# A change to a kernel

A Trainium2 kernel in raw Bass. Each change is traced through the code before it is run; then its result is given, and at the end why.

## The inputs

From the reference program:

~~~python
kernel_name = 'mk_gnn_ffn_d2_gnn_r8_3bb911'
~~~

The reference program's inputs, by name, type and shape:

~~~text
x: float32 [12500, 256]
src: int32 [212500]
dst: int32 [212500]
edge_weight: float32 [212500]
L0_gnn_W1: float32 [256, 64]
L0_gnn_b1: float32 [64]
L0_gnn_W2: float32 [64, 32]
L0_gnn_b2: float32 [32]
L0_gnn_Wd1: float32 [32, 64]
L0_gnn_bd1: float32 [64]
L0_gnn_Wd2: float32 [64, 256]
L0_gnn_bd2: float32 [256]
L0_ffn_sW1: float32 [256, 256]
L0_ffn_sb1: float32 [256]
L0_ffn_sW2: float32 [256, 128]
L0_ffn_sb2: float32 [128]
L0_ffn_sW3: float32 [128, 256]
L0_ffn_sb3: float32 [256]
L0_ffn_eW1: float32 [4, 256, 128]
L0_ffn_eb1: float32 [4, 128]
L0_ffn_eW2: float32 [4, 128, 64]
L0_ffn_eb2: float32 [4, 64]
L0_ffn_eW3: float32 [4, 64, 256]
L0_ffn_eb3: float32 [4, 256]
L0_ffn_gW: float32 [256, 4]
L0_ffn_gb: float32 [4]
L1_gnn_W: float32 [256, 256]
L1_gnn_attn_l: float32 [8, 32]
L1_gnn_attn_r: float32 [8, 32]
L1_ffn_attention_mask: float32 [8, 1, 1, 512]
L1_ffn_wr: float32 [256, 1]
L1_ffn_br: float32 [1]
L1_ffn_w1: float32 [256, 1024]
L1_ffn_b1: float32 [1024]
L1_ffn_w2: float32 [1024, 256]
L1_ffn_b2: float32 [256]
~~~

## The kernel

This version passes the check below. Parts that the changes do not touch are left out, as marked.

~~~python
import numpy as np
import concourse.bass as bass
from concourse import mybir
from contextlib import ExitStack
F32, BF16, I32 = mybir.dt.float32, mybir.dt.bfloat16, mybir.dt.int32
ALU, ACT, AX = mybir.AluOpType, mybir.ActivationFunctionType, mybir.AxisListType
P = 128
N, D = 12500, 256
E = 212500
TILES = -(-E // P)
TB = -(-TILES // P)
GW = 4
WIN = -(-N // P)
GROUPS = -(-WIN // GW)
W = GROUPS * GW
NP = W * P
SECT = 8
UNROLL = 4 * SECT
BLOCKS = -(-(TILES + WIN - 1) // UNROLL)
STEPS = BLOCKS * UNROLL
QUAD = 4
WBITS = 7
assert W <= 1 << WBITS
SLOTS = 1 << WBITS
LANES = 64
SB = -(-STEPS // P)
SP = SB * P
assert (STEPS - 1) - (TILES - 1) < W
LEAST = GW - 1
GATHERS = -(-(STEPS - LEAST * (GROUPS - 1)) // SECT) * SECT
assert (TILES - 1) + W == STEPS and SLOTS >= LEAST * GROUPS + 2 * SECT and SLOTS % LANES == 0
QUADS = STEPS // QUAD
# ... lines 33 to 38 stand in the diff
HID = 4 * D
TOP = N // 2 - 1
PICKED = -(-TOP // P)
RN = D + 1
RW = HEADS * (HD + 1) + HEADS
EPS = 1e-5
FAR = 1 << 20
NEG = -1e38
ds = bass.ds
class Own:
    def __init__(self, eng, sem):
        self.eng, self.sem, self.base, self.k = eng, sem, 0, 0
    def did(self, ins):
        ins.then_inc(self.sem, 1)
        self.k += 1
    def wait(self, back=0):
        self.eng.wait_ge(self.sem, self.base + self.k - back)
    def then(self, ins):
        self.did(ins)
        self.wait()
    def start(self):
        return self.base + self.k
    def turn(self, start, it, per):
        self.base, self.k = start + it * per, 0
# ... lines 63 to 65 left out
def over_groups(eng, body):
    with eng.Fori(0, GROUPS // 2) as gg:
        for h in range(2):
            body(gg * 2 + h, h)
    body(GROUPS - 1, 0)
# ... lines 71 to 78 left out
class Phase:
# ... lines 80 to 88 left out
    def sb(self, name, shape, dt=F32):
        return self.stack.enter_context(self.nc.sbuf_tensor(f"{self.name}_{name}", shape, dt))
    def ps(self, name, shape, dt=F32):
        return self.stack.enter_context(self.nc.psum_tensor(f"{self.name}_{name}", shape, dt))
    def sem(self, name):
        self.sems.append(self.nc.alloc_semaphore(f"{self.name}_{name}"))
        return self.sems[-1]
    def block(self):
        return self.stack.enter_context(self.nc.Block())
def bcast(ap, dims):
    return ap.to_broadcast(dims)
def constants(nc, K):
    with Phase(nc, "const") as ph:
        made, fixed = ph.sem("made"), ph.sem("fixed")
        tmp = ph.sb("tmp", [P, P])
        block = ph.block()
        @block.gpsimd
        def _(pool):
            pool.memset(K.ident[:, :], 0.0).then_inc(made, 1)
            pool.iota(K.iota[:, :], [[1, P]], base=0, channel_multiplier=0,
                      allow_small_or_imprecise_dtypes=True).then_inc(made, 1)
            pool.iota(K.real[:, :], [[P, W]], base=0, channel_multiplier=1,
                      allow_small_or_imprecise_dtypes=True).then_inc(made, 1)
            pool.iota(K.ncol[:, :], [[1, 1]], base=0, channel_multiplier=-1,
                      allow_small_or_imprecise_dtypes=True).then_inc(made, 1)
            pool.wait_ge(made, 4)
            pool.affine_select(out=K.ident[:, :], in_=K.ident[:, :], compare_op=ALU.not_equal, fill=1.0, base=0,
                               pattern=[[-1, P]], channel_multiplier=1).then_inc(made, 1)
        @block.vector
        def _(dve):
            dve.memset(K.ones[:, :], 1.0)
            dve.memset(K.onesb[:, :], 1.0)
            dve.memset(K.eps[:, :], EPS)
            dve.wait_ge(made, 5)
            dve.tensor_copy(K.iotab[:, :], K.iota[:, :])
            dve.tensor_scalar(K.real[:, :], K.real[:, :], float(N), None, ALU.is_lt)
def schedule(nc, K, src, dst, ew):
    G = GROUPS
    with Phase(nc, "sch") as ph:
# ... lines 128 to 140 left out
        first, until, jump, gat, gat_until, tile_jump, back_jump, number = (
            ph.sb(x, [G, 1]) for x in ("first", "until", "jump", "gat", "gat_until", "tile_jump", "back_jump", "number"))
# ... lines 143 to 163 left out
        padded, loaded = ph.sem("padded"), ph.sem("loaded")
        iotas, chain = ph.sem("iotas"), ph.sem("chain")
        et_ready, et_stored = ph.sem("et_ready"), ph.sem("et_stored")
        cmp_done, row_done, col_done = ph.sem("cmp_done"), ph.sem("row_done"), ph.sem("col_done")
        tile_ready, gathered = ph.sem("tile_ready"), ph.sem("gathered")
# ... lines 169 to 175 left out
        block = ph.block()
# ... lines 177 to 375 left out
        def _(act):
            for i in range(SB):
                act.wait_ge(tp_done, i + 1)
                src_t = tp[i % 3][:, :].rearrange("p (a s) -> p a s", a=3)
                act.activation(K.edges[:, :, i * P:(i + 1) * P], src_t[:, 0:2, :], ACT.Copy)
                act.activation(K.ew[:, i * P:(i + 1) * P], src_t[:, 2, :], ACT.Copy).then_inc(tp_free, 1)
            for k, bs in enumerate(thirds):
                act.wait_ge(src_turned, k + 1)
                act.activation(K.srct[:, bs[0] * P:(bs[-1] + 1) * P], tp[k % 3][:, 0:len(bs) * P], ACT.Copy
                               ).then_inc(src_kept, 1)
def gate(eng, token):
    eng.sem_inc(token, 1)
# ... lines 388 to 401 left out
def first_table(nc, K, x, w1):
    LO, HI, CHUNK, BLK = 4, 32, 64, 4
    PARTS, SLOTS_X, CHUNKS, LAG, EARLY = 3, 4, 5, 2, 3
# ... lines 405 to 411 left out
    PER = P * BLK // CHUNK
# ... lines 413 to 421 left out
    with Phase(nc, "t1") as ph:
        wt = ph.sb("wt", [P, 2, CH1])
# ... lines 424 to 443 left out
        pm = [ph.ps(f"pm{i}", [P, GW, CH1]) for i in range(2)]
# ... lines 445 to 452 left out
        block = ph.block()
        @block.sync
        def _(sp):
            def rows(g):
                slot = g % SLOTS_X
# ... lines 458 to 479 left out
            table = K.t1.rearrange("(w p) c -> p w c", p=P)
# ... lines 481 to 487 left out
        def _(pool):
            pool.memset(blank[:, :], 0.0).then_inc(blanked, 1)
            pool.wait_ge(normed, last - SLOTS_X + 1)
            pool.memset(xg[last % SLOTS_X][:, :, :], 0.0).then_inc(zeroed, 1)
        @block.vector
        def _(dve):
# ... lines 494 to 522 left out
            def stats(g):
                slot = g % SLOTS_X
# ... lines 525 to 567 left out
        def _(pe):
            def sums(u):
# ... lines 570 to 622 left out
            pe.wait_ge(evicted, GROUPS)
# ... lines 624 to 629 left out
        def _(act):
# ... lines 631 to 635 left out
            def sums_kept(u):
                n = steps_in_set(u)
                half_sets = CHUNK // n // 2
                for half in range(2):
                    use, at = use_of(u, half), first_set(u) + half * half_sets
                    act.wait_ge(pd_done, use + 1)
                    sums = pd[use % 2][:, 0:half_sets * n * PARTS * LO].rearrange("q (j k a) -> q j k a", k=n,
# ... lines 643 to 649 left out
            def turn_kept(c):
# ... lines 651 to 653 left out
                act.activation(partT[:, c, 0:n, :, :].rearrange("p k x l -> p l (k x)"), turned_part[:, :, 0:n * HI],
                               ACT.Copy).then_inc(pd_free, 1)
            def columns(g):
                act.wait_ge(turned, g + 1)
                if g >= 2:
                    act.wait_ge(mm_done, g - 1)
                act.activation(xt[g % 2][:, :, :], px[g % 2][:, :, :], ACT.Copy).then_inc(kept, 1)
            def evict(g):
                act.wait_ge(mm_done, g + 1)
                act.activation(K.acc1[:, windows(g), :], pm[g % 2][:, :, :], ACT.Copy).then_inc(evicted, 1)
            ordered_by_set(placeq, K.edges[:, 1, :]).then_inc(ordered, 1)
# ... lines 665 to 667 left out
            for g in range(GROUPS):
# ... lines 669 to 680 left out
                if g >= 2:
                    act.wait_ge(turned, g - 1)
                for i in range(GW):
                    w = g * GW + i
                    ins = act.activation(xn[g % 2][:, i, :], xg[g % SLOTS_X][:, i, :], ACT.Identity,
                                         bias=K.nmr[:, w:w + 1], scale=K.rs[:, w:w + 1])
# ... lines 687 to 696 left out
def gather_rows(pool, K, rows, table, gathered, arrived, mm_done, taken):
    counted = [arrived_by(q * QUAD + QUAD - 1) for q in range(QUADS)]
    for j in range(0, GATHERS, SECT):
        free = j + SECT - SLOTS + LEAST * GROUPS
        if free > 0:
            pool.wait_ge(mm_done, free)
        if j >= LANES:
            pool.wait_ge(arrived, 1 + next(q for q in range(QUADS) if counted[q] >= j + SECT - LANES))
        pool.sem_inc(taken, 1)
        for k in range(j, j + SECT):
            pool.indirect_dma_start(out=rows[:, k % SLOTS, :], out_offset=None, in_=table,
                                    in_offset=bass.IndirectOffsetOnAxis(ap=K.srct[:, k:k + 1], axis=0)
                                    ).then_inc(gathered[k % LANES], 16)
def rows_arrived(sp, q, gathered, arrived):
    for k in range(arrived_by(q * QUAD - 1) if q else 0, arrived_by(q * QUAD + QUAD - 1)):
        sp.wait_ge(gathered[k % LANES], 16 * (k // LANES + 1))
    sp.sem_inc(arrived, 1)
def unpack(nc, word, top):
    return [nc.s_assert_within((word >> (WBITS * i)) & ((1 << WBITS) - 1), 0, top,
                               skip_runtime_bounds_check_because="seven bits of the word")
            for i in range(QUAD)]
def quad_windows(eng, K, quad):
    return unpack(eng.bass, eng.value_load(K.wpack[0:1, ds(quad, 1)]), W - 1)
# ... lines 720 to 737 stand in the diff
            def ones_of(section, half, lap):
                act.wait_ge(stored[half], lap * 16 + 16)
                for k in range(SECT):
                    ins = act.activation(hot[:, half, k, :], K.iota[:, :], ACT.Abs,
                                         bias=K.edges[:, 1, ds(section * SECT + k, 1)], scale=-1.0)
                ins.then_inc(apart, 1)
                act.wait_ge(apart, section + 1)
                act.activation(hot[:, half, :, :], hot[:, half, :, :], ACT.Relu, bias=K.ones[:, 0:1], scale=-1.0
                               ).then_inc(made, 1)
# ... lines 747 to 764 stand in the diff
                rows_arrived(sp, q, gathered, arrived)
                sp.wait_ge(sel_ready, q + 1)
                sp.dma_start(K.selw[q], sel[:, q % RING * QUAD:(q % RING + 1) * QUAD, :].rearrange("p i n -> p (i n)")
                             ).then_inc(sel_stored[q % RING], 16)
            for q in range(RING):
# ... lines 770 to 883 stand in the diff
    R = L1 + 1 + PAIRS
    BANKS, PARTS = 3, 3
    G5 = NE + 1
    ROWS = PARTS * PARTS * G5
    WC, H1 = D + 2 * HEADS, HD + 1
    C = CH2
    with Phase(nc, "nod") as ph:
        rows = ph.sb("rows", [P, SLOTS, C])
        sel = ph.sb("sel", [P, RING * QUAD, P])
        dw1, db1 = ph.sb("dw1", [P, GW, CH1]), ph.sb("db1", [CH1, 1])
        dw2, db2 = ph.sb("dw2", [P, D]), ph.sb("db2", [P, 1])
        u = ph.sb("u", [P, GW, CH2])
# ... lines 896 to 930 left out
        at = ph.sb("at", [P, 2, D])
        pr = ph.sb("pr", [P, 2, D])
        ft = ph.sb("ft", [P, GW, RW])
        pm = [ph.ps(f"pm{i}", [P, QUAD, C]) for i in range(2)]
        px = ph.ps("px", [P, 2, GW * P])
        big = ph.ps("big", [P, GW, 512])
        po = big[:, 1:3, :].rearrange("p b (h c) -> p (b h) c", c=D)
        ring = [big[:, i, :] for i in (1, 2, 0)]
        pd = big[0:CH1, 0, :]
        pt, pg = big[:, 3, 0:P], big[:, 3, :]
        gathered = [ph.sem(f"gathered{k}") for k in range(LANES)]
        sel_loaded = [ph.sem(f"sel_loaded{q}") for q in range(RING)]
        (taken, mm_done, added, arrived, loaded, zeroed, prepared, spread_set, parted, stacked, chain, passed) = (
            ph.sem(x) for x in ("taken mm_done added arrived loaded zeroed prepared spread_set parted stacked chain "
                                "passed").split())
        (scaled, latent_turned, z_kept, d_done, d_kept, o_done, sig_done, x_loaded, x_stored, settled, rooted, ready,
         normed, turned, xt_kept) = (
            ph.sem(x) for x in ("scaled latent_turned z_kept d_done d_kept o_done sig_done x_loaded x_stored settled "
                                "rooted ready normed turned xt_kept").split())
        (ring_done, ring_kept, lg_done, shifted, exped, gated, exped2, weighed, g5_done, g5t_kept, gb_done, e2t_kept,
         out_done, f_done, f_kept, f_stored) = (
            ph.sem(x) for x in ("ring_done ring_kept lg_done shifted exped gated exped2 weighed g5_done g5t_kept "
# ... lines 953 to 968 stand in the diff
        @block.sync
        def _(sp):
            def selections(q):
                sp.dma_start(sel[:, q % RING * QUAD:(q % RING + 1) * QUAD, :].rearrange("p i n -> p (i n)"), K.selw[q]
                             ).then_inc(sel_loaded[q % RING], 16)
            def put(t, src_):
                sp.dma_start(t, src_).then_inc(loaded, 16)
            for q in range(RING - 1):
                selections(q)
            for i in range(GW):
                put(db2[i * CH2:(i + 1) * CH2, :], a["L0_gnn_b2"].unsqueeze(1))
            put(db1[:, :], a["L0_gnn_bd1"].unsqueeze(1))
            put(dw2[0:CH1, :], a["L0_gnn_Wd2"])
# ... lines 982 to 987 left out
            put(gb[:, :], a["L0_ffn_gb"].unsqueeze(0).to_broadcast([P, NE]))
# ... lines 989 to 1003 left out
            for q in range(QUADS):
                rows_arrived(sp, q, gathered, arrived)
                if q + RING - 1 < QUADS:
                    if q > 0:
                        sp.wait_ge(mm_done, q * QUAD)
                    selections(q + RING - 1)
        @block.tensor
        def _(pe):
            mm = nc.tensor.matmul
            def products(q, at_, lap, n):
                for i in range(n):
                    bank, slot = (at_ + i) % 2, (at_ + i) % RING
                    slots = quad_slots(pe, K, q + i)
                    pe.wait_ge(arrived, q + i + 1)
                    pe.wait_ge(sel_loaded[slot], lap * (16 * TURN_QUADS // RING) + 16 * ((at_ + i) // RING + 1))
                    if not isinstance(q, int) or q + i > 1:
                        pe.wait_ge(added, q * QUAD + i * QUAD)
                    for k in range(QUAD):
                        ins = mm(pm[bank][:, k, :], sel[:, slot * QUAD + k, :],
                                 rows[:, ds(slots[k], 1), :].rearrange("p a c -> p (a c)"), start=True, stop=True)
                    ins.then_inc(mm_done, QUAD)
            def latent(n):
                pe.wait_ge(f_kept, n + 1)
                pe.wait_ge(scaled, n + 1)
                nc.tensor.transpose(pt, u[:, :, :].rearrange("p w c -> p (w c)"), K.ident[:, :]).then_inc(latent_turned, 1)
# ... lines 1029 to 1048 left out
            def first(n, m):
                pe.wait_ge(ring_kept, n * R + m + 1)
                for k in range(2):
                    wt = sw1[:, k, m * P:(m + 1) * P] if m < 2 else ew1[:, m - 2, k, :]
# ... lines 1053 to 1096 left out
                ins.then_inc(f_done, 1)
            products(0, 0, 0, FIRST[0])
            pe.wait_ge(parted, 1)
            at_row = lambda j: place[:, j, :, :, :].rearrange("e j k f -> e (j k f)")
            for j in range(PARTS):
                mm(po[0:ROWS, 0, :], at_row(j), b3p[:, j, :], start=(j == 0), stop=(j == PARTS - 1))
# ... lines 1103 to 1109 stand in the diff
                    m = min(m, more - done)
                    products(q + done, at_ + done, lap, m)
                    done += m
                sums(2)
                latent(n)
                sums(1)
                widen(n)
                sums(1)
                decoded(n)
                sums(3)
                rows_turned(n, 0)
                sums(1)
                logits(n)
                for m in range(3):
                    first(n, m)
                sums(1)
                for m in range(3, L1):
                    first(n, m)
                sums(1)
# ... lines 1129 to 1142 left out
        def _(act):
            def row_block(g):
                return K.xd[rows_of_group(g), :].rearrange("(w p) c -> p w c", p=P)
            def normal_rows(n, half):
                act.wait_ge(ready, n * 2 + (half + 1))
                for i in range(GW):
                    ins = act.activation(xn[:, i, :], xg[:, i, :], ACT.Identity, bias=nm[:, i:i + 1],
                                         scale=rs[:, i:i + 1])
                ins.then_inc(normed, 1)
            def rooting(n, half):
                act.wait_ge(settled, n * 2 + (half + 1))
                act.activation(rs[:, :], st[:, :, 7], ACT.Sqrt, bias=K.eps[:, 0:1]).then_inc(rooted, 1)
            def rect(n, i, out, bias):
                act.wait_ge(ring_done, n * R + i + 1)
                act.activation(out, ring[i % BANKS], ACT.Relu, bias=bias).then_inc(ring_kept, 1)
            act.sem_inc(ring_kept, BANKS)
            act.sem_inc(f_kept, 1)
            act.sem_inc(f_stored, 16)
            act.sem_inc(x_stored, 16)
            act.wait_ge(loaded, 16 * LOADS)
            act.wait_ge(stacked, 1)
# ... lines 1164 to 1171 stand in the diff
                act.activation(zt[:, :], pt, ACT.Relu, bias=db2[:, 0:1]).then_inc(z_kept, 1)
                act.wait_ge(d_done, n + 1)
                act.activation(dt[0:CH1, :], pd, ACT.Relu, bias=db1[:, 0:1]).then_inc(d_kept, 1)
                act.wait_ge(o_done, n + 1)
                act.activation(sg[:, :, :], po, ACT.Sigmoid).then_inc(sig_done, 1)
# ... lines 1177 to 1187 left out
                act.activation(g5t[:, :], pg[0:ROWS, :], ACT.Copy).then_inc(g5t_kept, 1)
# ... lines 1189 to 1198 left out
                act.activation(ft[:, :, HEADS * H1:RW], big[:, :, D:D + HEADS], ACT.Copy).then_inc(f_kept, 1)
# ... lines 1200 to 1203 left out
            act.wait_ge(x_stored, GROUPS * 16 + 16)
            act.wait_ge(f_stored, GROUPS * 16 + 16)
        @block.vector
        def _(dve):
# ... lines 1208 to 1227 left out
            dve.wait_ge(loaded, 16 * LOADS)
# ... lines 1229 to 1233 left out
            for i in range(2):
                own.then(tt(pr[:, :, :], pw[:, :, 0:D], at[:, i, :].unsqueeze(1).to_broadcast([P, 2, D]), ALU.mult))
# ... lines 1236 to 1238 left out
            over = lambda t: t.unsqueeze(2).to_broadcast(X4)
            X5 = [P, GW, NE, NE]
            def add(q, at_, n):
                for i in range(n):
                    s = q * QUAD + i * QUAD
                    ws = quad_windows(dve, K, q + i)
                    dve.wait_ge(mm_done, s + QUAD)
                    for k in range(QUAD):
                        to = K.acc2[:, ds(ws[k], 1), :].rearrange("p a c -> p (a c)")
# ... lines 1248 to 1254 stand in the diff
            def statistics(n, half):
                for i in range(GW):
                    own.did(dve.bn_stats(st[:, i, 0:6], xg[:, i, :]))
                own.wait()
                gate(dve, passed)
# ... lines 1260 to 1268 left out
            def columns(n, half):
                dve.wait_ge(turned, n * 2 + (half + 1))
                dve.tensor_copy(xt[:, :, :], px[:, :, :]).then_inc(xt_kept, 1)
            def gates(n):
# ... lines 1273 to 1296 left out
                own.then(tt(g5[:, :, 0:NE], gt[:, :, :], over(sm[:, :]), ALU.mult))
                left = g5
                for k in range(PARTS):
                    own.then(dve.tensor_copy(gp[:, :, :, k, :],
                                             left[:, :, :].unsqueeze(2).to_broadcast([P, GW, PARTS, G5])))
# ... lines 1302 to 1307 left out
                    dve.wait_ge(gb_done, n * PAIRS + q + 1)
                    dve.wait_ge(ring_kept, n * R + BANKS + L1 + 1 + q + 1)
                    tt(e2t[:, q, :], e2[:, q, :], px[:, q, :], ALU.mult).then_inc(e2t_kept, 1)
            GATES = 17 + 5
            PER = 2 * (1 + 2 * GW + 1) + GATES
# ... lines 1313 to 1319 stand in the diff
                    nonlocal done
                    m = min(m, more - done)
                    add(q + done, at_ + done, m)
                    done += m
                scale(n, q)
                sums(4)
# ... lines 1326 to 1329 left out
                sums(1)
                inverses(n, 0)
                sums(2)
                columns(n, 0)
                sums(1)
                gates(n)
                sums(3)
                gated_experts(n)
                sums(1)
# ... lines 1339 to 1348 left out
def segment_flags(nc, K):
    with Phase(nc, "flag") as ph:
# ... lines 1351 to 1354 left out
        loaded, chain, made, stored = (ph.sem(x) for x in ("loaded", "chain", "made", "stored"))
        block = ph.block()
        segs = P // HEADS
        def backward(eng, i):
            at = K.thd[1, :].rearrange("(b g s) -> s g b", g=HEADS, s=segs)
            eng.dma_start(at[segs - 1 - i], th[i::segs, 1, :]).then_inc(stored, 16)
        @block.sync
        def _(sp):
            def keys(shift):
                return K.keyd[P + shift:P + shift + SP * P].rearrange("(b p e) -> p b e", p=P, e=P)
            sp.dma_start(ks[:, :, 1:P + 1], keys(0)).then_inc(loaded, 16)
            sp.dma_start(ks[:, :, 0:1], keys(-1)[:, :, 0:1]).then_inc(loaded, 16)
            sp.dma_start(ks[:, :, P + 1:P + 2], keys(1)[:, :, P - 1:P]).then_inc(loaded, 16)
            sp.wait_ge(made, 1)
            sp.dma_start(K.fld.rearrange("(b p) e -> p b e", p=P), flb[:, :, :]).then_inc(stored, 16)
            sp.dma_start(K.thd[0, :].rearrange("(b p) -> p b", p=P), th[:, 0, :]).then_inc(stored, 16)
            for i in range(0, segs, 2):
                backward(sp, i)
            sp.wait_ge(stored, 16 * (2 + segs))
        @block.scalar
        def _(act):
            act.wait_ge(made, 1)
            for i in range(1, segs, 2):
                backward(act, i)
        @block.vector
        def _(dve):
            own = Own(dve, chain)
            own.did(dve.memset(flb[:, :, :], 0.0))
            dve.wait_ge(loaded, 48)
            own.then(dve.tensor_tensor(fl[:, :, :], ks[:, :, 1:P + 2], ks[:, :, 0:P + 1], ALU.not_equal))
            own.then(dve.tensor_scalar(fl[:, :, :], fl[:, :, :], NEG, None, ALU.mult))
            own.did(dve.tensor_copy(flb[:, :, 0:P + 1], fl[:, :, :]))
            for i in range(2):
                own.did(dve.tensor_reduce(th[:, i, :], fl[:, :, i:i + P], AX.X, ALU.min))
            own.wait()
            dve.sem_inc(made, 1)
def attention(nc, K):
    SEGS, SECTS = P // HEADS, 6
    NB, NQ, SLOTS = STEPS // SEGS, SEGS // QUAD, SECTS * SECT
    PERIOD, PARTS, LONG = 3, 3, 9
    AHEAD = 2 * LONG
# ... lines 1396 to 1398 left out
    TURNS = (NB - 3) // LONG
    assert PERIOD * SEGS == SLOTS and SEGS == 2 * SECT and LONG % PERIOD == 0 and TURNS * LONG + 2 < NB
    with Phase(nc, "att") as ph:
        idx = ph.sb("idx", [P, AHEAD * SECT], I32)
        rows = ph.sb("rows", [P, SLOTS, RW])
        sel = ph.sb("sel", [P, SEGS, P])
# ... lines 1405 to 1419 left out
        pm = [ph.ps(f"pm{i}", [P, 512]) for i in range(QUAD)]
# ... lines 1421 to 1428 left out
        gathered = [ph.sem(f"gathered{k}") for k in range(SECTS)]
# ... lines 1430 to 1436 left out
        block = ph.block()
# ... lines 1438 to 1444 left out
        slot = lambda i, s: i % PERIOD * SEGS + s
        @block.sync
        def _(sp):
# ... lines 1448 to 1472 left out
            def body(b, more, most, further):
                if most:
                    sp.wait_ge(m_ready, b + 2)
                    flags(b + 2)
                for q in range(NQ):
                    if q == 2 and further:
                        sp.wait_ge(t_ready, b + 3)
                        places(b + 3)
                    if more:
                        sp.wait_ge(mm_done, b * SEGS + (q + 1) * QUAD)
                        selections(b + 1, q)
# ... lines 1484 to 1508 left out
        def _(act):
# ... lines 1510 to 1568 left out
            def body(turn, i, more, most):
# ... lines 1570 to 1591 left out
        def _(pe):
# ... lines 1593 to 1627 left out
            def sums(b, i, q, k0=0, k1=QUAD):
                if k0 == 0:
                    pe.wait_ge(weighed, b * NQ + q + 1)
                    pe.wait_ge(sel_loaded[q], b * 16 + 16)
                for k in range(k0, k1):
                    s = q * QUAD + k
                    pe.wait_ge(added, b * SEGS + s + 1)
                    mm(pm[k][:, 0:WIDTH], sel[:, s, :], rows[:, slot(i, s), 0:WIDTH],
                       start=True, stop=True).then_inc(mm_done, 1)
# ... lines 1637 to 1644 left out
            def body(turn, i, more, most):
# ... lines 1646 to 1673 left out
        def _(dve):
# ... lines 1675 to 1709 left out
            def exponents(n):
# ... lines 1711 to 1713 left out
                first, e = slice(0, HEADS), slice(P, P + HEADS)
# ... lines 1715 to 1731 left out
            def places(b, q):
                ws = quad_windows(dve, K, b * NQ + q)
# ... lines 1734 to 1740 left out
            def rescale(b, i, where):
                at, order = where
# ... lines 1743 to 1748 left out
            def add(b, q, where, k0=0, k1=QUAD):
                at, order = where
# ... lines 1751 to 1755 left out
            AHEAD = 1 + 1
            PER = AHEAD + 1 + 6 + 1
# ... lines 1758 to 1769 left out
            def body(turn, i, more, most):
# ... lines 1771 to 1804 left out
def attended(nc, K, wr, br, out):
    last = lambda g: isinstance(g, int) and g == GROUPS - 1
    far = lambda g: isinstance(g, int) and g >= GROUPS - 2
    with Phase(nc, "elu") as ph:
# ... lines 1809 to 1817 left out
        loaded, rows_out, base_out = ([ph.sem(f"{x}{i}") for i in range(2)] for x in ("loaded", "rows_out", "base_out"))
        chain, passed, low_ready, exped, used, settled, rooted, scaled, normed, based, weighted = (
            ph.sem(x) for x in ("chain", "passed", "low_ready", "exped", "used", "settled", "rooted", "scaled", "normed",
                                "based", "weighted"))
        block = ph.block()
        @block.sync
        def _(sp):
# ... lines 1825 to 1833 left out
            def body(g, h):
# ... lines 1835 to 1838 left out
                if last(g):
                    first = g * GW * P
# ... lines 1841 to 1857 left out
        def _(dve):
# ... lines 1859 to 1899 left out
            QUOTIENTS, ROWS, WEIGHTS, SCALES = 3, 2 + 2 * GW, GW + 2, 2
            PER = QUOTIENTS + ROWS + WEIGHTS + SCALES
            quotients(0, 0)
            dve.wait_ge(weights_in, 32)
            def body(g, h):
                own.turn(QUOTIENTS - WEIGHTS, g, PER)
                if isinstance(g, int) and g == 0:
                    own.base, own.k = QUOTIENTS, 0
                rows_of(g, h)
                if not last(g):
                    quotients(g + 1, 1 - h)
                if not (isinstance(g, int) and g == 0):
                    weights_of(g - 1, 1 - h)
                scales(g, h)
# ... lines 1914 to 1916 left out
        def _(act):
            act.wait_ge(low_ready, 1)
            act.activation(m[0][:, :, :], m[0][:, :, :], ACT.Exp).then_inc(exped, 1)
            def body(g, h):
# ... lines 1921 to 1933 left out
        def _(pool):
            pool.sem_inc(based, 2)
            def body(g, h):
                pool.wait_ge(normed, g + 1)
                pool.wait_ge(base_out[h], (g - h) * 8 + 16)
                pool.tensor_tensor(bs[h][:, :, :], xv[h][:, :, :], xr[h][:, :, 0:D], ALU.add).then_inc(based, 1)
            over_groups_after_first(pool, body)
def choose(nc, K):
    BITS, STEP = 16, 2
    TRIED = (1 << STEP) - 1
    with Phase(nc, "top") as ph:
# ... lines 1945 to 1949 left out
        cand, cnt, over = (ph.sb(x, [P, TRIED]) for x in ("cand", "cnt", "over"))
# ... lines 1951 to 1960 left out
        chain, counted, total, lower_ready, parts_ready, rows_named = (
            ph.sem(x) for x in ("chain", "counted", "total", "lower_ready", "parts_ready", "rows_named"))
        block = ph.block()
# ... lines 1964 to 1966 left out
        def _(pool):
            pool.memset(lower[:, :], 1.0).then_inc(lower_ready, 1)
            pool.wait_ge(lower_ready, 1)
            pool.affine_select(out=lower[:, :], in_=lower[:, :], compare_op=ALU.is_gt, fill=0.0, base=0,
                               pattern=[[1, P]], channel_multiplier=-1).then_inc(lower_ready, 1)
# ... lines 1972 to 2071 left out
def feed_forward(nc, K, w1, b1, w2, b2, out):
    M = HID // P
    RING = 4
# ... lines 2075 to 2077 left out
    with Phase(nc, "ffn") as ph:
# ... lines 2079 to 2087 left out
        py = ph.ps("py", [P, GW, D])
        rows_fetched = [ph.sem(f"rows_fetched{g}") for g in range(SETS)]
        base_fetched = [ph.sem(f"base_fetched{g}") for g in range(SETS)]
        loaded, turned, xt_kept, h_done, h_kept, y_done, y_used, y_ready, stored, chain = (
            ph.sem(x) for x in ("loaded", "turned", "xt_kept", "h_done", "h_kept", "y_done", "y_used", "y_ready",
                                "stored", "chain"))
        block = ph.block()
        @block.sync
        def _(sp):
            sp.dma_start(w1t[:, :, :], w1.rearrange("(k p) c -> p k c", p=P)).then_inc(loaded, 16)
            sp.dma_start(b1t[:, :], b1.rearrange("(m p) -> p m", p=P)).then_inc(loaded, 16)
            sp.dma_start(w2t[:, :, :], w2.rearrange("(k p) c -> p k c", p=P)).then_inc(loaded, 16)
            sp.dma_start(b2t[:, :], b2.unsqueeze(0).to_broadcast([P, D])).then_inc(loaded, 16)
# ... lines 2101 to 2120 left out
        def _(act):
            act.sem_inc(h_kept, RING)
            act.wait_ge(loaded, 64)
            for g in range(SETS):
                n = len(tiles(g)) * P
                for m in range(M):
                    act.wait_ge(h_done, g * M + m + 1)
                    act.activation(h1[:, m, 0:n], ring[m % RING][:, 0:n], ACT.Gelu_apprx_tanh, bias=b1t[:, m:m + 1]
                                   ).then_inc(h_kept, 1)
        @block.tensor
        def _(pe):
            def turn(g):
                pe.wait_ge(rows_fetched[g], 16 * len(tiles(g)))
                pe.wait_ge(xt_kept, g)
                for i, t in enumerate(tiles(g)):
                    for k in range(2):
                        ins = nc.tensor.transpose(px[:, k, i * P:(i + 1) * P], xr[:, t, k * P:(k + 1) * P],
                                                  K.ident[:, :])
                ins.then_inc(turned, 1)
            turn(0)
            pe.wait_ge(loaded, 64)
            for g in range(SETS):
# ... lines 2143 to 2153 left out
                pe.wait_ge(h_kept, RING + (g + 1) * M)
# ... lines 2155 to 2160 left out
        def _(dve):
            own = Own(dve, chain)
            def columns(g):
                n = len(tiles(g)) * P
                dve.wait_ge(turned, g + 1)
                dve.tensor_copy(xt[g % 2][:, :, 0:n], px[:, :, 0:n]).then_inc(xt_kept, 1)
            dve.wait_ge(loaded, 64)
# ... lines 2168 to 2184 left out
def build(nc, a, out, until=None, dump=None):
    K = Kept()
    with ExitStack() as stack:
        stack.enter_context(nc.allow_non_contiguous_dma(reason="biases over partitions, a few hundred elements"))
        def sb(name, shape, dt=F32):
            return stack.enter_context(nc.sbuf_tensor(name, shape, dt))
        def dram(name, shape, dt=F32):
            return nc.dram_tensor(name, shape, dt, kind="Internal").ap()
        K.etd = dram("edge_tiles", [TB * P, 3 * P])
        K.keyd = dram("keys", [P + SP * P + P])
        K.t1 = dram("table1", [NP, CH1])
        K.t2 = dram("table2", [NP, CH2])
        K.xd = dram("x_spilled", [NP, D])
        K.xnd = dram("x_normal", [NP, RN])
        K.ftd = dram("ft_rows", [NP, RW])
        K.fld = dram("flags", [SP, P + 2], BF16)
        K.srcd = dram("source_tiles", [TB * P, P])
        K.selw = dram("weighted_selections", [STEPS // QUAD, P, QUAD * P])
        K.thd = dram("crossings", [2, SP])
        K.seld = dram("selections", [STEPS // QUAD, P, QUAD * P])
        K.reld = dram("places", [SP * P], BF16)
        K.ident, K.ones, K.iota = sb("ident", [P, P]), sb("ones", [P, P]), sb("iota", [P, P])
        K.onesb, K.iotab = sb("onesb", [P, P], BF16), sb("iotab", [P, P], BF16)
        K.eps = sb("eps", [P, 1])
        K.real, K.ncol = sb("real", [P, W]), sb("ncol", [P, 1])
        K.iotaw = K.iota[:, 0:W]
        K.edges = sb("edges", [P, 2, SP])
        K.wpack = sb("wpack", [1, SP // QUAD], I32)
        K.wcol, K.order = sb("wcol", [P, SB]), sb("order", [1, GROUPS], I32)
        K.dis = sb("dis", [P, W])
        K.a2 = sb("a2", [P, W, HEADS])
        K.mv, K.rs, K.nmr = sb("mv", [P, W, 2]), sb("rs", [P, W]), sb("nmr", [P, W])
        constants(nc, K)
        with ExitStack() as stack2:
            K.ew = stack2.enter_context(nc.sbuf_tensor("edge_w", [P, SP], F32))
            K.spack = stack2.enter_context(nc.sbuf_tensor("slots_packed", [1, SP // QUAD], I32))
            K.srct = stack2.enter_context(nc.sbuf_tensor("sources", [P, SP], I32))
            schedule(nc, K, a["src"], a["dst"], a["edge_weight"])
            segment_flags(nc, K)
            K.acc2 = stack2.enter_context(nc.sbuf_tensor("acc2", [P, W, CH2], F32))
# ... lines 2225 to 2234 stand in the diff
        K.wv, K.picked = sb("wv", [P, W]), sb("picked", [P, PICKED], I32)
        with nc.sbuf_tensor("sums", [P, W, HEADS, HD + 1], F32) as acc:
            K.acc = acc
            attention(nc, K)
            if until == "att":
                return dump(nc, K)
# ... lines 2241 to 2243 left out
def kernel(**inputs):
# ... lines 2245 to 2248 left out
    aps = {name: nc.dram_tensor(name, v.shape, mybir.dt.from_np(v.dtype), kind="ExternalInput").ap()
# ... lines 2250 to 2253 left out
~~~

## The check

Each version is built for the chip and then run in the instruction-level simulator with its race detector on. The run must end, and the outputs must be finite and agree with the reference within bounds. A version can fail by a data race, a semaphore race, a deadlock, NaN or inf, wrong values, a read of memory that it has not written, or a refusal by the build. The simulator fills memory that was never written with NaN and refuses most reads of bytes that still belong to an earlier tile.

## Change 1, to the kernel above

~~~diff
--- before.py
+++ after.py
@@ -33,6 +33,8 @@
 PER_TURN = 5
 TURNS = GROUPS // PER_TURN
 TURN_QUADS = QUADS // TURNS
+FIRST = [-(-QUADS * (j + 1) // GROUPS) for j in range(PER_TURN + 1)]
+LENGTHS = [FIRST[j + 1] - FIRST[j] for j in range(PER_TURN)]
 assert TURNS * PER_TURN == GROUPS and TURNS * TURN_QUADS == QUADS and TURN_QUADS % QUAD == 0
 CH1, CH2 = 64, 32
 HEADS, HD = 8, 32
@@ -720,18 +722,40 @@
 def quad_slots(pe, K, quad):
     return unpack(pe.bass, pe.value_load(K.spack[0:1, ds(quad, 1)], min_val=0, max_val=(1 << WBITS * QUAD) - 1),
                   SLOTS - 1)
-def graph_sum(nc, K, name, table, acc, C):
-    RING = 4
-    with Phase(nc, name) as ph:
+def rows_of_group(g):
+    return ds(g * (GW * P), GW * P)
+def turns(eng, segment):
+    with eng.Fori(0, TURNS - 1) as t:
+        for j in range(PER_TURN):
+            segment(t * PER_TURN + j, t, j, LENGTHS[j])
+    for j in range(PER_TURN):
+        segment((TURNS - 1) * PER_TURN + j, TURNS - 1, j, LENGTHS[j] if j < PER_TURN - 1 else 0)
+def group_of(eng, K, k):
+    return eng.value_load(K.order[0:1, ds(k, 1)], min_val=0, max_val=GROUPS - 1)
+def row_bias(sp, tile, bias, sem):
+    sp.dma_start(tile, bias.unsqueeze(0).to_broadcast([P, bias.shape[0]])).then_inc(sem, 16)
+def first_sum(nc, K, b1, w2):
+    RING, C, HALF = 4, CH1, 2
+    TURN_SECTIONS = TURN_QUADS * QUAD // SECT
+    LATER = 4
+    section_at = lambda j: -(-FIRST[j] * QUAD // SECT)
+    assert TURN_SECTIONS % HALF == 0 and TURN_QUADS % RING == 0
+    with Phase(nc, "conv1") as ph:
         rows = ph.sb("rows", [P, SLOTS, C])
-        hot = ph.sb("hot", [P, 2, SECT, P])
-        stored = [ph.sem(f"stored{h}") for h in range(2)]
+        hot = ph.sb("hot", [P, HALF, SECT, P])
+        stored = [ph.sem(f"stored{h}") for h in range(HALF)]
         sel = ph.sb("sel", [P, RING * QUAD, P])
+        wt, bt = ph.sb("wt", [CH1, CH2]), ph.sb("bt", [P, CH1])
+        u, tb = ph.sb("u", [P, GW, CH1]), ph.sb("tb", [P, GW, CH2])
+        ht = ph.sb("ht", [CH1, GW * P])
         pm = [ph.ps(f"pm{i}", [P, QUAD, C]) for i in range(RING)]
+        pt, pv = ph.ps("pt", [CH1, GW * P]), ph.ps("pv", [P, GW, CH2])
         gathered = [ph.sem(f"gathered{k}") for k in range(LANES)]
         sel_stored = [ph.sem(f"sel_stored{q}") for q in range(RING)]
         taken, sel_ready, mm_done, added, arrived, apart, made = (
             ph.sem(x) for x in ("taken", "sel_ready", "mm_done", "added", "arrived", "apart", "made"))
+        loaded, biased, turned, kept, table_done, scaled, table_stored, chain = (
+            ph.sem(x) for x in ("loaded", "biased", "turned", "kept", "table_done", "scaled", "table_stored", "chain"))
         block = ph.block()
         @block.scalar
         def _(act):
@@ -747,18 +771,36 @@
                 act.wait_ge(made, section + 1)
                 act.dma_start(K.seld[ds(section * 2, 2)].rearrange("q p f -> p q f"),
                               hot[:, half, :, :].rearrange("p (q i) n -> p q (i n)", i=QUAD)).then_inc(stored[half], 16)
-            for h in range(2):
+            def sections(t, at, n):
+                for i in range(at, at + n):
+                    ones_of(t * TURN_SECTIONS + i, i % HALF, t * (TURN_SECTIONS // HALF) + i // HALF)
+            for h in range(HALF):
                 act.sem_inc(stored[h], 16)
-            with act.Fori(0, STEPS // SECT // 2) as lap:
-                for h in range(2):
-                    ones_of(lap * 2 + h, h, lap)
-            for h in range(2):
-                act.wait_ge(stored[h], 16 + STEPS // SECT // 2 * 16)
+            act.sem_inc(table_done, 1)
+            act.sem_inc(table_stored, 16)
+            sections(0, 0, section_at(0))
+            def segment(n, t, j, more):
+                g = group_of(act, K, n)
+                act.wait_ge(turned, n + 1)
+                act.wait_ge(table_done, n + 1)
+                act.activation(ht[:, :], pt[:, :], ACT.Relu).then_inc(kept, 1)
+                at, count = section_at(j), section_at(j + 1) - section_at(j) if more else 0
+                sections(t, at, min(LATER, count))
+                act.wait_ge(scaled, n + 1)
+                act.dma_start(K.t2[rows_of_group(g), :].rearrange("(w p) c -> p w c", p=P), tb[:, :, :]
+                              ).then_inc(table_stored, 16)
+                sections(t, at + LATER, max(0, count - LATER))
+            turns(act, segment)
+            for h in range(HALF):
+                act.wait_ge(stored[h], 16 + STEPS // SECT // HALF * 16)
+            act.wait_ge(table_stored, 16 + GROUPS * 16)
         @block.gpsimd
         def _(pool):
-            gather_rows(pool, K, rows, table, gathered, arrived, mm_done, taken)
+            gather_rows(pool, K, rows, K.t1, gathered, arrived, mm_done, taken)
         @block.sync
         def _(sp):
+            sp.dma_start(wt[:, :], w2).then_inc(loaded, 16)
+            row_bias(sp, bt[:, :], b1, loaded)
             for q in range(RING):
                 sp.sem_inc(sel_stored[q], 16)
             for q in range(QUADS):
@@ -770,114 +812,90 @@
                 sp.wait_ge(sel_stored[q], 16 + QUADS // RING * 16)
         @block.vector
         def _(dve):
-            def select(q, lap, first):
-                dve.wait_ge(sel_stored[q], lap * 16 + 16)
+            own = Own(dve, chain)
+            tt = dve.tensor_tensor
+            def select(slot, lap, first):
+                dve.wait_ge(sel_stored[slot], lap * 16 + 16)
                 for i in range(QUAD):
                     s = first + i
-                    ins = dve.tensor_scalar(sel[:, q * QUAD + i, :], K.iota[:, :], K.edges[:, 1, ds(s, 1)],
+                    ins = dve.tensor_scalar(sel[:, slot * QUAD + i, :], K.iota[:, :], K.edges[:, 1, ds(s, 1)],
                                             K.ew[:, ds(s, 1)], ALU.is_equal, ALU.mult)
                 ins.then_inc(sel_ready, 1)
+            def sums(t, at, n):
+                for i in range(at, at + n):
+                    q, s = t * TURN_QUADS + i, t * (TURN_QUADS * QUAD) + i * QUAD
+                    ws = quad_windows(dve, K, q)
+                    select((i + 1) % RING, t * (TURN_QUADS // RING) + (i + 1) // RING, s + QUAD)
+                    dve.wait_ge(mm_done, s + QUAD)
+                    for k in range(QUAD):
+                        to = K.acc1[:, ds(ws[k], 1), :].rearrange("p a c -> p (a c)")
+                        dve.wait_ge(added, s + k + 1)
+                        tt(to, to, pm[i % RING][:, k, :], ALU.add).then_inc(added, 1)
+            def over(g, c):
+                return K.dis[:, ds(g * GW, GW)].unsqueeze(2).to_broadcast([P, GW, c])
+            def biased_sums(n, t, j):
+                g = group_of(dve, K, n)
+                dve.wait_ge(added, t * (TURN_QUADS * QUAD) + (FIRST[j] * QUAD + 1))
+                dve.wait_ge(turned, n + 1)
+                own.then(tt(u[:, :, :], K.acc1[:, ds(g * GW, GW), :], over(g, CH1), ALU.mult))
+                own.then(tt(u[:, :, :], u[:, :, :], bt[:, :].unsqueeze(1).to_broadcast([P, GW, CH1]), ALU.add))
+                dve.sem_inc(biased, 1)
+                return g
+            def table_rows(n, g):
+                dve.wait_ge(table_done, n + 2)
+                dve.wait_ge(table_stored, n * 16 + 16)
+                own.then(tt(tb[:, :, :], pv[:, :, :], over(g, CH2), ALU.mult))
+                dve.sem_inc(scaled, 1)
+                own.then(dve.tensor_copy(K.acc2[:, ds(g * GW, GW), :], tb[:, :, :]))
+            PER = 4
             dve.sem_inc(added, 1)
+            dve.sem_inc(turned, 1)
+            dve.wait_ge(loaded, 32)
             select(0, 0, 0)
-            with dve.Fori(0, QUADS // RING) as b:
-                for q in range(RING):
-                    s = b * (RING * QUAD) + q * QUAD
-                    ws = quad_windows(dve, K, b * RING + q)
-                    select((q + 1) % RING, b + (q + 1) // RING, s + QUAD)
-                    dve.wait_ge(mm_done, s + QUAD)
-                    for i in range(QUAD):
-                        a = acc[:, ds(ws[i], 1), :].rearrange("p a c -> p (a c)")
-                        dve.wait_ge(added, s + i + 1)
-                        dve.tensor_tensor(a, a, pm[q][:, i, :], ALU.add).then_inc(added, 1)
+            sums(0, 0, FIRST[0])
+            start = own.start()
+            def segment(n, t, j, more):
+                own.turn(start, n, PER)
+                g = biased_sums(n, t, j)
+                sums(t, FIRST[j], min(3, more))
+                table_rows(n, g)
+                sums(t, FIRST[j] + 3, max(0, more - 3))
+                assert own.k == PER
+            turns(dve, segment)
         @block.tensor
         def _(pe):
-            with pe.Fori(0, QUADS // RING) as b:
-                for q in range(RING):
-                    slots = quad_slots(pe, K, b * RING + q)
-                    pe.wait_ge(sel_ready, b * RING + q + 1)
-                    pe.wait_ge(arrived, b * RING + q + 1)
-                    for i in range(QUAD):
-                        ins = nc.tensor.matmul(pm[q][:, i, :], sel[:, q * QUAD + i, :],
-                                               rows[:, ds(slots[i], 1), :].rearrange("p a c -> p (a c)"),
+            def products(t, at, n):
+                for i in range(at, at + n):
+                    q = t * TURN_QUADS + i
+                    slots = quad_slots(pe, K, q)
+                    pe.wait_ge(sel_ready, q + 1)
+                    pe.wait_ge(arrived, q + 1)
+                    for k in range(QUAD):
+                        ins = nc.tensor.matmul(pm[i % RING][:, k, :], sel[:, i % RING * QUAD + k, :],
+                                               rows[:, ds(slots[k], 1), :].rearrange("p a c -> p (a c)"),
                                                start=True, stop=True)
                     ins.then_inc(mm_done, QUAD)
-def row_bias(sp, tile, bias, sem):
-    sp.dma_start(tile, bias.unsqueeze(0).to_broadcast([P, bias.shape[0]])).then_inc(sem, 16)
-def scaled_sums(dve, K, u, acc, bias, g):
-    for i in range(GW):
-        w = g * GW + i
-        ins = dve.scalar_tensor_tensor(out=u[:, i, :], in0=acc[:, ds(w, 1), :].rearrange("p a c -> p (a c)"),
-                                       scalar=K.dis[:, ds(w, 1)], in1=bias, op0=ALU.mult, op1=ALU.add)
-    return ins
-def second_table(nc, K, b1, w2):
-    with Phase(nc, "t2") as ph:
-        wt, bt = ph.sb("wt", [CH1, CH2]), ph.sb("bt", [P, CH1])
-        u = [ph.sb(f"u{i}", [P, GW, CH1]) for i in range(2)]
-        v = [ph.sb(f"v{i}", [P, GW, CH1]) for i in range(2)]
-        ht = [ph.sb(f"ht{i}", [CH1, GW * P]) for i in range(2)]
-        pt = [ph.ps(f"pt{i}", [CH1, GW * P]) for i in range(2)]
-        pm = [ph.ps(f"pm{i}", [P, GW, CH2]) for i in range(2)]
-        loaded, summed, relued, turned, kept, mm_done, scaled, stored, passed = (
-            ph.sem(x) for x in ("loaded", "summed", "relued", "turned", "kept", "mm_done", "scaled", "stored",
-                                "passed"))
-        block = ph.block()
-        @block.vector
-        def _(dve):
-            dve.wait_ge(loaded, 32)
-            dve.sem_inc(scaled, 2)
-            scaled_sums(dve, K, u[0], K.acc1, bt[:, :], 0).then_inc(summed, 1)
-            def body(g, h):
-                if not (isinstance(g, int) and g == GROUPS - 1):
-                    dve.wait_ge(relued, g + 2)
-                    scaled_sums(dve, K, u[1 - h], K.acc1, bt[:, :], g + 1).then_inc(summed, 1)
-                dve.wait_ge(mm_done, g + 3)
+            pe.sem_inc(kept, 1)
+            pe.sem_inc(scaled, 1)
+            pe.wait_ge(loaded, 32)
+            products(0, 0, FIRST[0])
+            def segment(n, t, j, more):
+                products(t, FIRST[j], min(1, more))
+                pe.wait_ge(biased, n + 1)
+                pe.wait_ge(kept, n + 1)
                 for i in range(GW):
-                    w = g * GW + i
-                    ins = dve.tensor_scalar(K.acc2[:, ds(w, 1), :].rearrange("p a c -> p (a c)"), pm[h][:, i, :],
-                                            K.dis[:, ds(w, 1)], None, ALU.mult)
-                ins.then_inc(scaled, 1)
-            over_groups(dve, body)
-        @block.scalar
-        def _(act):
-            act.sem_inc(turned, 2)
-            act.sem_inc(mm_done, 2)
-            act.sem_inc(relued, 1)
-            def body(g, h):
-                act.wait_ge(summed, g + 1)
-                act.wait_ge(turned, g + 1)
-                act.activation(v[h][:, :, :], u[h][:, :, :], ACT.Relu).then_inc(relued, 1)
-                act.wait_ge(turned, g + 3)
-                act.wait_ge(mm_done, g + 1)
-                act.activation(ht[h][:, :], pt[h][:, :], ACT.Copy).then_inc(kept, 1)
-            over_groups(act, body)
-        @block.tensor
-        def _(pe):
-            pe.wait_ge(loaded, 32)
-            def body(g, h):
-                pe.wait_ge(relued, g + 2)
-                gate(pe, passed)
+                    ins = nc.tensor.transpose(pt[:, i * P:(i + 1) * P], u[:, i, :], K.ident[:, :])
+                ins.then_inc(turned, 1)
+                products(t, FIRST[j] + 1, min(1, more))
+                pe.wait_ge(kept, n + 2)
+                pe.wait_ge(scaled, n + 1)
                 for i in range(GW):
-                    ins = nc.tensor.transpose(pt[h][:, i * P:(i + 1) * P], v[h][:, i, :], K.ident[:, :])
-                ins.then_inc(turned, 1)
-                pe.wait_ge(kept, g + 1)
-                pe.wait_ge(scaled, g + 1)
-                for i in range(GW):
-                    ins = nc.tensor.matmul(pm[h][:, i, :], ht[h][:, i * P:(i + 1) * P], wt[:, :], start=True, stop=True)
-                ins.then_inc(mm_done, 1)
-            over_groups(pe, body)
-        @block.sync
-        def _(sp):
-            sp.dma_start(wt[:, :], w2).then_inc(loaded, 16)
-            row_bias(sp, bt[:, :], b1, loaded)
-            sp.wait_ge(scaled, GROUPS + 2)
-            sp.dma_start(K.t2.rearrange("(w p) c -> p w c", p=P), K.acc2[:, :, :]).then_inc(stored, 16)
-            sp.wait_ge(stored, 16)
-def rows_of_group(g):
-    return ds(g * (GW * P), GW * P)
+                    ins = nc.tensor.matmul(pv[:, i, :], ht[:, i * P:(i + 1) * P], wt[:, :], start=True, stop=True)
+                ins.then_inc(table_done, 1)
+                products(t, FIRST[j] + 2, max(0, more - 2))
+            turns(pe, segment)
 def nodes(nc, K, a):
     RING = QUAD
-    FIRST = [-(-QUADS * (j + 1) // GROUPS) for j in range(GROUPS + 1)]
-    LENGTHS = [FIRST[j + 1] - FIRST[j] for j in range(PER_TURN)]
     NE, EH1, EH2, SH1, SH2 = 4, 128, 64, 256, 128
     PAIRS = NE * EH2 // P
     L1 = 2 + NE
@@ -953,16 +971,6 @@
                                 "gb_done e2t_kept out_done f_done f_kept f_stored").split())
         block = ph.block()
         LOADS = 17 + 2 * GW + 3 + 3
-        def turns(eng, segment):
-            with eng.Fori(0, TURNS - 1) as t:
-                for j in range(PER_TURN):
-                    segment(t * PER_TURN + j, t * TURN_QUADS + FIRST[j], FIRST[j], t, LENGTHS[j])
-            t = TURNS - 1
-            for j in range(PER_TURN):
-                more = LENGTHS[j] if j < PER_TURN - 1 else 0
-                segment(t * PER_TURN + j, t * TURN_QUADS + FIRST[j], FIRST[j], t, more)
-        def group_of(eng, k):
-            return eng.value_load(K.order[0:1, ds(k, 1)], min_val=0, max_val=GROUPS - 1)
         @block.gpsimd
         def _(pool):
             gather_rows(pool, K, rows, K.t2, gathered, arrived, mm_done, taken)
@@ -1103,7 +1111,8 @@
             mm(po[0:ROWS, 2, :], at_row(0), over_pair[:, :], start=True, stop=True).then_inc(stacked, 1)
             pe.wait_ge(prepared, 1)
             pe.wait_ge(spread_set, 1)
-            def segment(n, q, at_, lap, more):
+            def segment(n, lap, j, more):
+                q, at_ = lap * TURN_QUADS + FIRST[j], FIRST[j]
                 done = 0
                 def sums(m):
                     nonlocal done
@@ -1164,8 +1173,8 @@
             act.activation(b3k[:, :], po[0:ROWS, 0, :], ACT.Copy)
             act.activation(spread[:, :, :].rearrange("k q c -> k (q c)"), po[0:ROWS, 2, :], ACT.Copy
                            ).then_inc(spread_set, 1)
-            def segment(n, q, at_, lap, more):
-                g = group_of(act, n)
+            def segment(n, lap, j, more):
+                g = group_of(act, K, n)
                 act.wait_ge(x_stored, n * 16 + 16)
                 act.dma_start(xg[:, :, :], row_block(g)).then_inc(x_loaded, 16)
                 act.wait_ge(latent_turned, n + 1)
@@ -1248,7 +1257,7 @@
                         dve.wait_ge(added, s + (k + QUAD))
                         tt(to, to, pm[(at_ + i) % 2][:, k, :], ALU.add).then_inc(added, 1)
             def scale(n, q):
-                g = group_of(dve, n)
+                g = group_of(dve, K, n)
                 dve.wait_ge(added, q * QUAD + QUAD)
                 tt(u[:, :, :], K.acc2[:, ds(g * GW, GW), :],
                    K.dis[:, ds(g * GW, GW)].unsqueeze(2).to_broadcast([P, GW, CH2]), ALU.mult).then_inc(scaled, 1)
@@ -1313,7 +1322,8 @@
             dve.sem_inc(added, QUAD)
             add(0, 0, FIRST[0])
             start = own.start()
-            def segment(n, q, at_, lap, more):
+            def segment(n, lap, j, more):
+                q, at_ = lap * TURN_QUADS + FIRST[j], FIRST[j]
                 own.turn(start, n, PER)
                 done = 0
                 def sums(m):
@@ -2225,10 +2235,7 @@
             with nc.sbuf_tensor("acc1", [P, W, CH1], F32) as acc1:
                 K.acc1 = acc1
                 first_table(nc, K, a["x"], a["L0_gnn_W1"])
-                graph_sum(nc, K, "conv1", K.t1, K.acc1, CH1)
-                if until == "conv1":
-                    return dump(nc, K)
-                second_table(nc, K, a["L0_gnn_b1"], a["L0_gnn_W2"])
+                first_sum(nc, K, a["L0_gnn_b1"], a["L0_gnn_W2"])
             nodes(nc, K, a)
             if until == "proj":
                 return dump(nc, K)
~~~

### Trace

1. Diff hunks in order.
   - `FIRST`, `LENGTHS` become module constants.
   - `graph_sum` becomes `first_sum`: new SBUF `wt`, `bt`, `u`, `tb`, `ht`, new PSUM `pt`, `pv`, and semaphores `loaded`, `biased`, `turned`, `kept`, `table_done`, `scaled`, `table_stored`, `chain`.
   - ACT gets `segment` with the Relu and the store to `K.t2`. Pool reads `K.t1` directly. SP loads the weights.
   - DVE gets `sums`, `biased_sums`, `table_rows`. PE gets `products`, transposes and the W2 matmuls.
   - `scaled_sums` and `second_table` go away.
   - `nodes` takes the shared `turns`, `group_of` and new `segment` arguments. `build` calls `first_sum`.

2. Constants. TILES=1661, WIN=98, GROUPS=25, W=100, STEPS=1760, QUADS=440, TURNS=5, TURN_QUADS=88. `FIRST` = 18, 36, 53, 71, 88, 106. `LENGTHS` = 18, 17, 18, 17, 18, summing to 88. The last turn ends with j=3 at i=87, quad 352+87=439, and j=4 has `more`=0. All 440 quads run once.

3. Sections. `section_at` = 9, 18, 27, 36, 44, 53, and TURN_SECTIONS=44. The prologue makes 0..8. Turn 0, j=4 makes 44..52, which is turn 1's 0..8. The last section is 4*44+43=219 of 220. The `stored` lap is t*22+i//2, with final wait 16+110*16. This closes.

4. Are `nodes` arguments unchanged? Old `q` was `t * TURN_QUADS + FIRST[j]`, and the new `segment` computes that from `lap` and `j`. The old and new lists share entries 0..5. Equal values.

5. Space. New SBUF is about 4 KiB beside 48 KiB of `rows`, `hot`, `sel` and well under 100 KiB kept. PSUM is 4+1+1 banks if each tensor takes a bank, and every tensor fits one bank. The transposes are fp32 [128,64] to [64,128], and the Relu reads PSUM on ACT. Legal operands.

6. DVE chain. `biased_sums` has two `own.then`, `table_rows` two, so k=4=PER. `start`=0, and `turn` sets base n*4. The read of `K.acc1` waits on `added` at 352t + 4*FIRST[j] + 1. At n=0 that is 73, the seed plus 72 adds. All sums of the first 18 quads are finished. The order list and the same schedule already serve `nodes`.

7. Handshake on `u`. `dve.sem_inc(turned, 1)` seeds 1, and each PE group of transposes adds 1 by `ins.then_inc(turned, 1)`. Hence after transposes n the value is n+2. DVE waits `turned` at n+1 before it overwrites `u`, which means transposes n-1 are done. Right for DVE.

8. Handshake on `pt`. ACT executes
   `act.wait_ge(turned, n + 1)`, `act.wait_ge(table_done, n + 1)`, then `act.activation(ht[:, :], pt[:, :], ACT.Relu)`.
   Does n+1 prove transposes n? By step 7 it needs n+2. At n=0 the value 1 comes from DVE's seed alone. `table_done` at 1 is ACT's own seed. Could another wait on ACT hold it back? Before it stand only `sections(0, 0, 9)`, which wait on `stored`, `apart`, `made`, and the `group_of` load. None depends on PE or on DVE's sums. The suspicion stands: ACT may read `pt` before any transpose writes it.

9. Timing at n=0. ACT has nine sections: eight 128-element activations with a pointer bias, roughly 0.3 to 0.4 µs each, and one Relu of 1024 elements, about 1 µs. That is near 30 to 40 µs, plus stores. PE needs 19 quads of gathered rows, at least 73 indirect DMAs from Pool. The Trainium skill's DMA page puts SWDGE first byte near 1 µs and has Q7 code building the descriptors, so about 72 µs or more is likely. It then needs DVE's sums and `biased`. ACT is therefore expected at `pt` first. In this phase `pt` has no writer but the transposes. Its bytes are unwritten or another phase's.

10. Middle trip n=7. ACT waits `turned` at 8, which is met by transposes 6 (value 8). `table_done` at 8 says W2 matmul 6 is done. It then reads `pt` holding group 6's columns, while PE may write transposes 7. PE's `pe.wait_ge(kept, n + 1)` is 8, met by Relu 6, so Relu 7 and transposes 7 have no order in either direction. This is an unordered pair on one PSUM bank. The skill's PSUM page says the hardware does not arbitrate such access.

11. Handshake on `tb`. PE seeds `scaled` with 1 and DVE adds 1 per group, so rows n are ready at n+2. ACT has `act.wait_ge(scaled, n + 1)` before the DMA of `tb`. At n=0 PE's seed meets it, and the store reads `tb` before DVE's multiply. It is the same fault, later in ACT's stream. DVE's `table_stored` at n*16+16 is met by the seed for n=0, so it does not order DVE's write against that DMA.

12. Other counts. `kept`: seed 1, PE waits n+1 before `pt` and n+2 before the W2 matmul, both the right numbers for a Relu n that had itself waited correctly. `table_done`: seed 1, DVE waits n+2 before `pv`, correct. PE waits `scaled` at n+1 before `pv`, which means DVE's read n-1 is finished, correct. `K.acc2` is written for all 25 groups from `tb`.

13. Deadlock? ACT's early Relu raises `kept` to 2. PE passes, the transposes raise `turned` to 2, and DVE moves on. PE's `products` up to one or two quads past FIRST[j] need `added` only through the gather ring, and DVE does three quads before `table_rows`. No cycle is seen.

14. Semaphore ambiguity? PE's increment of `turned` follows `biased`, hence follows DVE's seed. DVE's increment of `scaled` follows `table_done` from PE, after PE's seed. No ambiguous wait arises.

15. Weighing. ACT's waits on `turned` and `scaled` are each one too low. The missing order exists on every schedule, and a detector would name it as a race on `pt` or `tb` once the second access arrives. In time, however, ACT's first Relu should come tens of µs before the first transpose and so reads PSUM that this phase never wrote. The simulator is said to refuse such a read. The forecast is a read of unwritten or foreign bytes first, with the data race on the same bytes a close second.

Verdict before the run: it reads memory that it has not written, or goes out of bounds (chance of passing: 3 in 100).

### Result

The version read memory that it had not written, or went out of bounds.

~~~text
RuntimeError: Attempt to read data for psum tensor conv1_pt (id: 16) accessed memory that's potentially conflicting with
  - t1_px1 (line 94, 
~~~

## Trying a fix

Steps 8 and 15 found this: `conv1_pt` (id 16) is read over bytes of `t1_px1`, whose line 94 is the failing version's PSUM helper; the message is cut there. ACT's waits must count the seed plus n+1 increments: `turned` needs n + 2, and step 11's `scaled` likewise.

~~~diff
--- before.py
+++ after.py
@@ -782,10 +782,10 @@
             def segment(n, t, j, more):
                 g = group_of(act, K, n)
-                act.wait_ge(turned, n + 1)
+                act.wait_ge(turned, n + 2)
                 act.wait_ge(table_done, n + 1)
                 act.activation(ht[:, :], pt[:, :], ACT.Relu).then_inc(kept, 1)
                 at, count = section_at(j), section_at(j + 1) - section_at(j) if more else 0
                 sections(t, at, min(LATER, count))
-                act.wait_ge(scaled, n + 1)
+                act.wait_ge(scaled, n + 2)
                 act.dma_start(K.t2[rows_of_group(g), :].rearrange("(w p) c -> p w c", p=P), tb[:, :, :]
                               ).then_inc(table_stored, 16)
~~~

Relu n now follows transposes n, and store n follows DVE's write of `tb`. Both counts end at 26 for n=24, which the seed plus 25 groups supply. The stricter waits could close a cycle, but PE transposes before it waits for `kept` at n + 2, and DVE's third quad needs only the W2 matmul before it. The left-out lines and anything that the early failure hid remain the risk. Chance of passing: 88 in 100.

The patched version passed the check.

The pass confirms the raised counts, both of which rest on printed lines. The two waits were changed together, so `scaled` at n + 2 was not proven alone, and the patched version was not run on a chip. The patch cures the fault and keeps the merged phase whole. The forecast's "needs only the W2 matmul" is false: DVE's third quad also waits, through PE's product, on `sel_ready` and `arrived`.

## Why change 1 failed

The code gives the rule: a wait for trip n's data on a seeded semaphore must count the seed plus the producer's increments through trip n, which on ACT is n + 2 for both `turned` and `scaled`. In the removed `second_table`, a seed of 2 went with `act.wait_ge(turned, g + 3)`, and SP stored only after `sp.wait_ge(scaled, GROUPS + 2)`.

A chip would be harmed (not run): `pt` and `tb` could be read stale or with the previous group's data, so `K.t2` could be wrong.

The trace in hindsight. The forecast was right, and by the real cause: steps 7, 8 and 11 decided it. Step 9's timing was an estimate; the run bears out that ACT came first. The slip on `tb` never showed in a message, since the run stopped at `pt`.

Step 14, "No ambiguous wait arises", is wrong for the failing version. It leaves out `table_stored`: DVE's wait for 32 at n=1 counts the seed and store 0, but with `scaled` at n + 1 store 1 is ordered neither after that wait nor after store 0 has completed. With `scaled` at n + 2 store 1 follows that wait.

Step 13 gives a false reason: no wait in `gather_rows`, `rows_arrived` or `products` is on `added`. PE is held to DVE's progress by `pe.wait_ge(sel_ready, q + 1)`, since DVE selects quad q only after its adds of quad q-2. The absence of deadlock is borne out for the patched version only.

To carry over. Where semaphores are pre-seeded, as when double-buffered stages are folded to one buffer, recompute each wait for trip n's data as the seed plus the producer's increments through trip n. At n=0 the seed alone may meet a wait for a free buffer, but never a wait for trip 0's data.
